# A change to a kernel

A Trainium2 kernel in raw Bass for eight cores. Each change is traced through the code before it is run; then its result is given, and at the end why.

## The inputs

From the reference program:

~~~python
kernel_name = 'mk_sandwich_d1_jaxref_1024_862c37'
def setup_inputs(seed: int = 0):
    np.random.seed(seed)
    _w = jnp.asarray
    def _L0_attn_setup():
        import jax, jax.numpy as jnp
        import numpy as np
        B, T = (4, 4096)
        D_MODEL, N_HEADS = (1024, 16)
        N_SINKS, WINDOW = (4, 512)
        D_HEAD = D_MODEL // N_HEADS
        key = jax.random.key(seed)
        k1, k2, k3, k4, k5 = jax.random.split(key, 5)
        s = D_MODEL ** (-0.5)
        x = jax.random.normal(k1, (B, T, D_MODEL), dtype=jnp.float32)
        Wq = jax.random.normal(k2, (D_MODEL, D_MODEL), dtype=jnp.float32) * s
        Wk = jax.random.normal(k3, (D_MODEL, D_MODEL), dtype=jnp.float32) * s
        Wv = jax.random.normal(k4, (D_MODEL, D_MODEL), dtype=jnp.float32) * s
        Wo = jax.random.normal(k5, (D_MODEL, D_MODEL), dtype=jnp.float32) * s
        return {'x': x, 'Wq': Wq, 'Wk': Wk, 'Wv': Wv, 'Wo': Wo}
    _L0_attn_in = _L0_attn_setup()
    def _L0_ffn_setup():
        import jax, jax.numpy as jnp
        import numpy as np
        def _bitlinear(x, w_latent):
            scale = jax.lax.stop_gradient(jnp.clip(jnp.mean(jnp.abs(w_latent), axis=1, keepdims=True), 1e-05, None))
            tern = jnp.clip(jnp.round(w_latent / scale), -1.0, 1.0)
            w = w_latent + jax.lax.stop_gradient(tern - w_latent)
            return x @ (w * scale).T
        key = jax.random.key(seed)
        ks = jax.random.split(key, 6)
        dim, hidden, rank = (1024, 4096, 16)
        B, S = (4, 4096)
        x = jax.random.normal(ks[0], (B, S, dim), dtype=jnp.float32)
        w_fc = 0.02 * jax.random.normal(ks[1], (hidden, dim), dtype=jnp.float32)
        w_proj = 0.02 * jax.random.normal(ks[2], (dim, hidden), dtype=jnp.float32)
        u = 0.02 * jax.random.normal(ks[3], (hidden, rank), dtype=jnp.float32)
        v = 0.02 * jax.random.normal(ks[4], (rank, dim), dtype=jnp.float32)
        fast_b = jax.random.normal(ks[5], (rank, rank), dtype=jnp.float32)
        gate = jnp.float32(0.05)
        return {'x': x, 'fast_b': fast_b, 'w_fc': w_fc, 'w_proj': w_proj, 'u': u, 'v': v, 'gate': gate}
    _L0_ffn_in = _L0_ffn_setup()
    _d = {
        "L0_attn_x": _L0_attn_in["x"],
        "L0_attn_Wq": _L0_attn_in["Wq"],
        "L0_attn_Wk": _L0_attn_in["Wk"],
        "L0_attn_Wv": _L0_attn_in["Wv"],
        "L0_attn_Wo": _L0_attn_in["Wo"],
        "L0_ffn_fast_b": _L0_ffn_in["fast_b"],
        "L0_ffn_w_fc": _L0_ffn_in["w_fc"],
        "L0_ffn_w_proj": _L0_ffn_in["w_proj"],
        "L0_ffn_u": _L0_ffn_in["u"],
        "L0_ffn_v": _L0_ffn_in["v"],
        "L0_ffn_gate": _L0_ffn_in["gate"],
    }
    _x0 = _d["L0_attn_x"]
    _d["L0_attn_x"] = jax.random.normal(jax.random.fold_in(jax.random.key(seed), 1), (2, 16384, 1024), dtype=_x0.dtype)
    del _x0
    return _d
~~~

## The kernel

This version passes the check below. Parts that the changes do not touch are left out, as marked.

~~~python
import numpy as np
from contextlib import ExitStack
import concourse.bass as bass
import concourse.mybir as mybir
from concourse.bass_utils import run_bass_kernel_spmd
F32 = mybir.dt.float32
BF16 = mybir.dt.bfloat16
FP8 = mybir.dt.float8e4
AF = mybir.ActivationFunctionType
ALU = mybir.AluOpType
AX = mybir.AxisListType
B, T, D = 2, 16384, 1024
HF, R = 4096, 16
NH, DH, SINKS, WIN, CTX = 16, 64, 4, 512, 516
CPB = 4
ACT_TOT = 516
ACT0 = T - ACT_TOT
NACT = ACT_TOT // CPB
NIN = ACT0 // CPB
TOK = NIN + NACT
EPS = 1e-5
NEG = -1.0e9
TT = 512
NTILE = TOK // TT
NSUB = TT // 128
NI = TOK // 128
ROWB = TOK - 256
DCN = D // 128
HCN = HF // 128
OCN = D // 128
NFU = HF // 128
NPU = OCN * 4
NUNIT = NFU + NPU
GRP = 4
NSLOT = 7
AHEAD = 6
NG = 6
GROWS = [128, 128, 128, 128, 128, 5]
CA, CB, CS, CN = 512, 640, 641, 645
T_QUAD = NG + 1
QSTEPS = 17
T_LAST = T_QUAD + 4 * QSTEPS
T_WO = T_LAST + 3
T_NORM = T_WO + 4
STEP_S = {3: 0, 8: 1, 11: 2, 14: 3}
STEP_T = {4: 0, 9: 1, 12: 2, 15: 3}
STEP_O = {7: 0, 10: 1, 13: 2, 16: 3}
def fc_step(j, hc):
    return 4 + 16 * (j - 1) + hc // 4
def proj_step(j, s, half):
    return s if j == 0 else 4 + 16 * (j - 1) + 8 + 2 * s + half
def build_nc():
    nc = bass.Bass("TRN2", target_bir_lowering=False)
    DI = lambda n, s: nc.dram_tensor(n, s, F32, kind="ExternalInput")
    t_x = DI("x", [TOK, D])
    t_ctx = DI("ctx", [CN, D])
    t_mw = DI("mw", [128, WIN])
    t_ms = DI("ms", [NH, SINKS])
    t_cvec = DI("cvec", [128, 8])
    t_id = DI("ident", [128, 128])
    t_wq = DI("wq", [4 * 128, DCN * 256])
    t_wk = DI("wk", [4 * 128, DCN * 256])
    t_wv = DI("wv", [4 * 128, DCN * 256])
    t_wo = DI("wo", [4 * 128, DCN * 256])
    t_wfc = DI("wfc", [HF, D])
    t_wpj = DI("wpj", [D, HF])
    t_u = DI("u", [HF, R])
    t_v = DI("v", [R, D])
    t_fbT = DI("fbT", [R, R])
    t_gate = DI("gate", [R, 1])
    t_xa = nc.dram_tensor("xa", [NACT, D], F32, kind="Internal")
    t_out = nc.dram_tensor("out", [TOK, D], F32, kind="ExternalOutput")
    with ExitStack() as octx:
        sbuf = lambda n, s, dt: octx.enter_context(nc.sbuf_tensor(n, s, dt))
        s_fc = sbuf("Sfc", [128, DCN * HF], BF16)
        s_pj = sbuf("Spj", [128, HCN * D], FP8)
        hsc2 = sbuf("hsc2", [128, NFU], F32)
        oscb = sbuf("oscb", [128, D], F32)
        cvec = sbuf("cvecs", [128, 8], F32)
        identb = sbuf("identb", [128, 128], BF16)
        identf = sbuf("identf", [128, 128], F32)
        r2 = sbuf("r2", [128, HCN * TT], BF16)
        xnT = sbuf("xnT", [128, DCN * TT], BF16)
        xs = [sbuf(f"xs{i}", [128, D], F32) for i in range(2)]
        xn = [sbuf(f"xn{i}", [128, D], BF16) for i in range(2)]
        rpp = [sbuf(f"rpp{i}", [128, TT], F32) for i in range(2)]
        st6 = sbuf("st6", [128, 12], F32)
        s2 = sbuf("s2", [128, 12], F32)
        mv1 = sbuf("mv1", [128, 2 * NI], F32)
        mv2 = sbuf("mv2", [128, 2 * NI], F32)
        lv1 = sbuf("lv1", [128, NI], F32)
        lv2 = sbuf("lv2", [128, NI], F32)
        rs1 = sbuf("rs1", [128, NI], F32)
        rs2 = sbuf("rs2", [128, NI], F32)
        wsum = sbuf("wsum", [128, NUNIT], F32)
        thr = sbuf("thr", [128, NFU + OCN], F32)
        nthr = sbuf("nthr", [128, NFU + OCN], F32)
        rthr = sbuf("rthr", [128, NFU], F32)
        stg = [sbuf(f"stg{i}", [128, D], F32) for i in range(4)]
        with ExitStack() as pctx:
            psb = lambda n, s, dt: pctx.enter_context(nc.sbuf_tensor(n, s, dt))
# ... lines 102 to 107 left out
            us = psb("us", [128, NFU * R], F32)
            gfold = psb("gfold", [16, D], BF16)
            fbTf = psb("fbTf", [16, R], F32)
            fbTg = psb("fbTg", [16, R], F32)
            gatef = psb("gatef", [16, 1], F32)
        with ExitStack() as actx:
            asb = lambda n, s, dt: actx.enter_context(nc.sbuf_tensor(n, s, dt))
            ctxT = asb("ctxT", [128, DCN * CN + 2], BF16)
            wsl = [asb(f"wsl{i}", [128, DCN * 256], BF16) for i in range(2)]
            QA = asb("QA", [128, 256], BF16)
            QB = asb("QB", [128, DCN * NH], BF16)
            KS = asb("KS", [128, DCN * SINKS], BF16)
            VS = asb("VS", [SINKS, D], BF16)
            mask = asb("mask", [128, WIN], BF16)
            msB = asb("msB", [NH, SINKS], F32)
            OT = asb("OT", [128, DCN * NACT + 2], BF16)
# ... lines 124 to 131 left out
            with ExitStack() as lctx:
                lsb = lambda n, s, dt: lctx.enter_context(
                    nc.sbuf_tensor(n, s, dt))
                lrow = lsb("lrow", [128, D], F32)
                lnb = lsb("lnb", [128, D], BF16)
            with ExitStack() as kctx:
                ksb = lambda n, s, dt: kctx.enter_context(
                    nc.sbuf_tensor(n, s, dt))
                KT = ksb("KT", [128, 2 * WIN], BF16)
                Vt = ksb("Vt", [128, 4 * 256], BF16)
                Pb = ksb("Pb", [128, CTX], BF16)
                PT = ksb("PT", [128, 640], BF16)
            with ExitStack() as yctx:
                yB = yctx.enter_context(nc.sbuf_tensor("yB", [1, D], F32))
        fcb = [octx.enter_context(nc.psum_tensor(f"fcb{i}", [128, 512], F32))
               for i in range(3)]
        pjp = octx.enter_context(nc.psum_tensor("pjp", [128, 1024], F32))
        xp = octx.enter_context(nc.psum_tensor("xp", [128, 1024], F32))
        pt = octx.enter_context(nc.psum_tensor("pt", [128, 1024], BF16))
        pjb = [pjp[:, 0:512], pjp[:, 512:1024]]
        xh = [xp[:, 0:512], xp[:, 512:1024]]
        held = [xh[0], xh[1], fcb[0][:], fcb[1][:]]
        tbank = [b.bitcast(BF16) for b in pjb]
        xb = [b.bitcast(BF16) for b in xh]
        v3 = lambda t, w: t[:].rearrange("p (c t) -> p c t", t=w)
        sfc3 = v3(s_fc, HF)
        us3 = v3(us, R)
        xnT3 = v3(xnT, TT)
        eps_p = cvec[:, 3:4]
        vsb = stg[NSLOT - 1][0:16, :]
        xr = stg[0:2]
        yy = stg[2:4]
        ctxT3 = ctxT[:, 0:DCN * CN].rearrange("p (c t) -> p c t", t=CN)
        OT3 = OT[:, 0:DCN * NACT].rearrange("p (c t) -> p c t", t=NACT)
        yA = ctxT[:, 0:2 * D].bitcast(F32)
        xA = ctxT[:, 2 * D:4 * D].bitcast(F32)
        xB = wsl[0][0:1, :].bitcast(F32)
        def spj_cols(n):
            q, k = divmod(n - NFU, 4)
            return s_pj[:].rearrange("p (c o) -> p c o", o=D)[
                :, 8 * k:8 * k + 8, q * 128:q * 128 + 128]
        sem = lambda n: octx.enter_context(nc.semaphore(n))
        d_cst = sem("d_cst")
        d_cv = sem("d_cv")
        d_w = sem("d_w")
        d_stg = [sem(f"d_stg{i}") for i in range(NSLOT)]
        d_xs = [sem("d_xs0"), sem("d_xs1")]
        d_xr = [sem("d_xr0"), sem("d_xr1")]
        d_out = [sem("d_out0"), sem("d_out1")]
        d_row = sem("d_row")
        d_msk = sem("d_msk")
        d_wt = [sem("d_wt0"), sem("d_wt1")]
        d_act = sem("d_act")
        d_xaw = sem("d_xaw")
        a_fbg = sem("a_fbg")
        p_g = sem("p_g")
        a_g = sem("a_g")
        a_abs = sem("a_abs")
        v_thr = sem("v_thr")
        v_us = sem("v_us")
        p_ut = sem("p_ut")
        a_ut = sem("a_ut")
        v_ab = sem("v_ab")
        p_lr = sem("p_lr")
# ... lines 196 to 235 left out
        p_xt = sem("p_xt")
        a_xt = sem("a_xt")
        v_y = sem("v_y")
        v_st = sem("v_st")
# ... lines 240 to 244 left out
        block = octx.enter_context(nc.Block())
        @block.sync
        def _(sync):
            def wload(n):
                if n >= NSLOT:
                    sync.wait_ge(v_ab, n - NSLOT + 1)
                if n < NFU:
                    src = t_wfc[n * 128:(n + 1) * 128, :]
                else:
                    q, k = divmod(n - NFU, 4)
                    src = t_wpj[q * 128:(q + 1) * 128, k * D:(k + 1) * D]
                sync.dma_start(stg[n % NSLOT][:], src).then_inc(
                    d_stg[n % NSLOT], 16)
            def load(dst, i, landed):
                if i >= NI - 2:
                    sync.wait_ge(d_xaw, 32)
                if i == NI - 1:
                    sync.dma_start(dst[:], t_xa[0:128, :]).then_inc(landed,
                                                                    16)
                    return
                sync.dma_start(dst[:], t_x[i * 128:(i + 1) * 128, :]
                               ).then_inc(landed, 16)
                if i == NI - 2:
                    sync.wait_ge(landed, 16 * (i // 2 + 1))
                    sync.dma_start(dst[0:1, :], t_xa[128:129, :]
                                   ).then_inc(landed, 16)
            def after_norm1(i):
                if i + 2 < NI:
                    sync.wait_ge(v_xn, i + 1)
                    load(xs[i % 2], i + 2, d_xs[i % 2])
            def after_norm2(i):
                sync.wait_ge(v_out, i + 1)
                sync.dma_start(t_out[i * 128:(i + 1) * 128, :], yy[i % 2][:]
                               ).then_inc(d_out[i % 2], 16)
                if i + 2 < NI:
                    load(xr[i % 2], i + 2, d_xr[i % 2])
            load(xs[0], 0, d_xs[0])
            wload(0)
            load(xs[1], 1, d_xs[1])
            wload(1)
            sync.dma_start(cvec[:], t_cvec[:, :]).then_inc(d_cv, 16)
            sync.dma_start(vsb, t_v[:, :]).then_inc(d_w, 16)
            for dst, src in [(fbTf, t_fbT), (gatef, t_gate), (identf, t_id)]:
                sync.dma_start(dst[:], src[:, :]).then_inc(d_w, 16)
            wload(2)
            wload(3)
            sync.dma_start(us3, t_u.rearrange("(c p) r -> p c r", p=128)
                           ).then_inc(d_w, 16)
            wload(4)
            after_norm1(0)
            wload(5)
            after_norm1(1)
            sync.wait_ge(p_g, 1)
            for n in range(NSLOT - 1, NUNIT):
                if n == 12:
                    after_norm1(2)
                    after_norm1(3)
                wload(n)
            sync.wait_ge(v_ab, NUNIT)
            load(xr[0], 0, d_xr[0])
            load(xr[1], 1, d_xr[1])
            for j in range(NTILE):
                i = NSUB * j
                if j > 0:
                    after_norm2(i - 1)
                after_norm1(i + 4)
                after_norm2(i)
                after_norm1(i + 5)
                after_norm2(i + 1)
                after_norm1(i + 6)
                after_norm1(i + 7)
                after_norm2(i + 2)
            after_norm2(NI - 1)
            sync.wait_ge(d_out[0], 16 * (NI // 2))
            sync.wait_ge(d_out[1], 16 * (NI // 2))
        @block.gpsimd
        def _(gp):
            def rows(g):
                if g > 0:
                    gp.wait_ge(v_lnr, g)
                gp.dma_start(lrow[0:GROWS[g], :],
                             t_ctx[g * 128:g * 128 + GROWS[g], :]
                             ).then_inc(d_row, 16)
            def weights(m, src):
                gp.dma_start(wsl[m % 2][:], src).then_inc(d_wt[m % 2], 16)
            piece = lambda t, q: t[q * 128:(q + 1) * 128, :]
            gp.dma_start(identb[:], t_id[:, :]).then_inc(d_cst, 16)
            gp.wait_ge(p_un, NUNIT)
            rows(0)
# ... lines 334 to 341 left out
            for q in range(4):
                gp.wait_ge(p_k, 2 * q + 2)
                weights(3 * q + 2, piece(t_wv, q))
                gp.wait_ge(p_q, q + 1)
                weights(3 * q + 3, piece(t_wk, q + 1) if q < 3 else
                        piece(t_wo, 0))
                gp.wait_ge(p_v, 2 * q + 2)
                weights(3 * q + 4, piece(t_wq, q + 1) if q < 3 else
                        piece(t_wo, 1))
            gp.dma_start(xA, t_ctx[CA:CA + 128, :]).then_inc(d_act, 16)
# ... lines 352 to 355 left out
            gp.wait_ge(p_wo, 3)
            gp.dma_start(xB, t_ctx[CB:CB + 1, :]).then_inc(d_act, 16)
            gp.wait_ge(v_att, 1)
            gp.dma_start(t_xa[0:128, :], yA).then_inc(d_xaw, 16)
            gp.wait_ge(v_att, 2)
            gp.dma_start(t_xa[128:129, :], yB[:]).then_inc(d_xaw, 16)
        @block.tensor
        def _(te):
            def turn(i):
                te.wait_ge(v_xn, i + 1)
                if i > 0:
                    te.wait_ge(a_xt, i)
                for dc in range(DCN):
                    tr = te.transpose(pt[:, dc * 128:dc * 128 + 128],
                                      xn[i % 2][:, dc * 128:dc * 128 + 128],
                                      identb[:])
                tr.then_inc(p_xt, 1)
            def fc(j, hc):
                n = HCN * j + hc
                if n > 2:
                    te.wait_ge(v_r2, n - 2)
                if j == 0:
                    te.wait_ge(a_ev, hc + 1)
                if j == 1 and hc < 3:
                    te.wait_ge((a_osc, v_y, v_y)[hc], (2, 5, 7)[hc])
                for dci in range(DCN):
                    mm = te.matmul(
                        fcb[n % 3][:, 0:TT],
                        s_fc[:, dci * HF + hc * 128:dci * HF + hc * 128 + 128],
                        xnT[:, dci * TT:(dci + 1) * TT],
                        start=(dci == 0), stop=(dci == DCN - 1))
                mm.then_inc(p_fc, 1)
            def proj_part(i, half, lo, hi, dst):
                j, s = divmod(i, NSUB)
                for hc in range(lo, hi):
                    if s == 0 and half == 0:
                        te.wait_ge(v_r2, HCN * j + hc + 1)
                    mm = te.matmul(
                        dst,
                        r2[:, hc * TT + s * 128:hc * TT + s * 128 + 128],
                        s_pj[:, hc * D + half * 512:
                             hc * D + half * 512 + 512],
                        start=(hc == 0), stop=(hc == HCN - 1))
                return mm
            def proj(i, half):
                n = 2 * i + half
                if i < NSUB:
                    if i > 1:
                        te.wait_ge(v_y, n - 3)
                    proj_part(i, 1, 0, HCN, pjb[i % 2]).then_inc(p_pj, 2)
                    return
                te.wait_ge(v_y, n - 1)
                proj_part(i, half, 0, HCN, pjb[half]).then_inc(p_pj, 1)
            def ut(g):
                te.wait_ge(v_us, g + 1)
                if g > 0:
                    te.wait_ge(a_ut, g)
                for k in range(GRP):
                    c = ((g % 2) * GRP + k) * R
                    tr = te.transpose(pt[0:16, k * 128:k * 128 + 128],
                                      usd[:, c:c + R], identb[:])
                tr.then_inc(p_ut, 1)
            def low_rank(n):
                g, k = divmod(n, GRP)
                c = ((g % 2) * GRP + k) * 128
                te.wait_ge(a_ut, g + 1)
                for half in range(2):
                    if n > 0:
                        te.wait_ge(v_lr, 2 * (n - 1) + half + 1)
                    te.matmul(xh[half], uTs[0:16, c:c + 128],
                              gfold[0:16, half * 512:half * 512 + 512],
                              start=True, stop=True).then_inc(p_lr, 1)
            def unit(n):
                if n > 1:
                    te.wait_ge(a_ev, n - 1)
                te.wait_ge(v_ab, n + 1)
                for blk in range(DCN):
                    cols = slice(blk * 128, blk * 128 + 128)
                    mm = te.transpose(tbank[n % 2][:, cols],
                                      tern[n % 3][:, cols], identb[:])
                mm.then_inc(p_un, 1)
            def out_scale(q):
                if q == 0:
                    te.wait_ge(v_r2, HCN)
                if q == 4:
                    te.wait_ge(a_osc, 1)
                te.wait_ge(v_thr, NFU // GRP + q + 1)
                te.matmul(fcb[2][:, (q % 4) * 128:(q % 4) * 128 + 128],
                          thr[:, NFU + q:NFU + q + 1].broadcast_to((128, 128)),
                          identf[:], start=True, stop=True).then_inc(p_osc, 1)
            def wt(m):
                te.wait_ge(d_wt[m % 2], 16 * (m // 2 + 1))
                return wsl[m % 2]
# ... lines 449 to 541 left out
            def turn_p(h):
                te.wait_ge(v_pn, h + 1)
                for kc in range(4):
                    te.transpose(xb[0][:, kc * 128:kc * 128 + 128],
                                 Pb[:, kc * 128:kc * 128 + 128], identb[:])
                te.transpose(xb[0][0:SINKS, 512:640], Pb[:, WIN:CTX],
                             identb[:]).then_inc(p_t, 1)
# ... lines 549 to 562 left out
            def row_scores():
                te.wait_ge(a_t, NH)
                for c in range(DCN):
                    mm = te.matmul(xh[0][0:NH, 0:SINKS],
                                   QB[:, c * NH:c * NH + NH],
                                   KS[:, c * 4:c * 4 + 4],
                                   start=(c == 0), stop=(c == DCN - 1))
                mm.then_inc(p_s, 1)
            def row_turn():
                te.wait_ge(v_pn, NH + 1)
                te.transpose(xb[0][0:SINKS, 0:NH], pB[:],
                             identb[0:NH, 0:NH]).then_inc(p_bt, 1)
# ... lines 575 to 582 left out
            def outputs(p):
                w = wt(12 + p)
                if p == 0:
                    te.wait_ge(a_bo, 1)
                if p == 2:
                    te.wait_ge(a_wo, 1)
                cols = slice((p % 2) * 256, (p % 2) * 256 + 256)
                for c in range(DCN):
                    te.matmul(xh[0][:, cols], OT3[:, c, 0:128],
                              w[:, c * 256:c * 256 + 256],
                              start=(c == 0), stop=(c == DCN - 1))
                for c in range(DCN):
                    mm = te.matmul(xh[1][0:1, cols], OT3[:, c, 128:129],
                                   w[:, c * 256:c * 256 + 256],
                                   start=(c == 0), stop=(c == DCN - 1))
                mm.then_inc(p_wo, 1)
            def attend(t):
                if 1 <= t <= NG:
                    ln_turn(t - 1)
                elif T_QUAD <= t < T_LAST:
# ... lines 603 to 611 left out
                    elif s in STEP_T:
                        turn_p(4 * q + STEP_T[s])
                    else:
                        weighted(4 * q + STEP_O[s])
                elif t == T_LAST:
                    row_scores()
                elif t == T_LAST + 1:
                    row_turn()
                elif t == T_LAST + 2:
                    row_weighted()
                elif T_WO <= t < T_WO + 4:
                    outputs(t - T_WO)
            te.wait_ge(d_cst, 16)
            te.wait_ge(a_fbg, 1)
            te.wait_ge(d_w, 80)
            for half in range(2):
                mm = te.matmul(pjb[half][0:16, :], fbTg[:],
                               vsb[:, half * 512:half * 512 + 512],
                               start=True, stop=True)
            mm.then_inc(p_g, 1)
            turn(0)
            turn(1)
            te.wait_ge(a_xt, 2)
            ut(0)
            te.wait_ge(a_ut, 1)
            te.wait_ge(a_g, 1)
            low_rank(0)
            turn(2)
            turn(3)
            te.wait_ge(a_xt, NSUB)
            low_rank(1)
            low_rank(2)
            for n in range(NUNIT):
                if n % GRP == 1 and n + 3 < NFU:
                    ut(n // GRP + 1)
                unit(n)
                if 1 <= n <= HCN:
                    fc(0, n - 1)
                if n + 3 < NFU:
                    low_rank(n + 3)
                if n > NFU and n % GRP == 2:
                    out_scale((n - NFU) // 4)
                if n >= NFU + 16:
                    m = n - NFU - 16
                    if m == 0:
                        te.wait_ge(a_ev, NFU + 16)
                    mm = proj_part(m // 4, 0, m % 4 * 8, m % 4 * 8 + 8,
                                   held[m // 4])
                    if m % 4 == 3:
                        mm.then_inc(p_early, 1)
            te.wait_ge(a_ev, NUNIT)
            for j in range(NTILE):
                i = NSUB * j
                if j > 0:
                    te.wait_ge(a_xt, i + 4)
                    for hc in range(HCN):
                        fc(j, hc)
                        if hc % 4 == 3:
                            attend(fc_step(j, hc))
                for s in range(NSUB):
                    if j > 0:
                        proj(i + s, 0)
                        attend(proj_step(j, s, 0))
                    if j + 1 < NTILE and s == 3:
                        turn(i + 7)
                    proj(i + s, 1)
                    if j + 1 < NTILE and s < 3:
                        turn(i + 4 + s)
                    attend(proj_step(j, s, 1))
        @block.scalar
        def _(sc):
            own = [0]
            def settled(inst):
                own[0] += 1
                inst.then_inc(a_own, 1)
                sc.wait_ge(a_own, own[0])
            def rstd(dst, tmp, var):
                n = var.shape[0]
                settled(sc.activation(tmp, var, AF.Ln, bias=eps_p[0:n, :]))
                return sc.activation(dst, tmp, AF.Exp, scale=-0.5)
            def rstd1(i):
                sc.wait_ge(v_x1, i + 1)
                rstd(rs1[:, i:i + 1], lv1[:, i:i + 1],
                     mv1[:, 2 * i + 1:2 * i + 2]).then_inc(a_x1, 1)
            def rstd2(i):
                sc.wait_ge(v_y2, i + 1)
                rstd(rs2[:, i:i + 1], lv2[:, i:i + 1],
                     mv2[:, 2 * i + 1:2 * i + 2]).then_inc(a_y2, 1)
            def turned(i):
                s = i % NSUB
                sc.wait_ge(p_xt, i + 1)
                sc.activation(xnT3[:, :, s * 128:s * 128 + 128],
                              pt[:].rearrange("p (c t) -> p c t", t=128),
                              AF.Copy).then_inc(a_xt, 1)
            def relu(j, hc):
                n = HCN * j + hc
                if n > 1:
                    sc.wait_ge(v_r2, n - 1)
                sc.wait_ge(p_fc, n + 1)
                sc.activation(rpp[n % 2][:], fcb[n % 3][:, 0:TT], AF.Relu,
                              scale=hsc2[:, hc:hc + 1]).then_inc(a_rl, 1)
            def abssum(n):
                sc.wait_ge(d_stg[n % NSLOT], 16 * (n // NSLOT + 1))
                if n > 0:
                    sc.wait_ge(a_abs, n)
                sc.activation(absd[:], stg[n % NSLOT][:], AF.Abs,
                              accum_out=wsum[:, n:n + 1]).then_inc(a_abs, 1)
            def evac(n):
                sc.wait_ge(p_un, n + 1)
                src = tbank[n % 2].rearrange("p (c t) -> p c t", t=128)
                dst = (sfc3[:, :, n * 128:n * 128 + 128] if n < NFU else
                       spj_cols(n))
                if n < NFU:
                    sc.activation(dst, src, AF.Copy).then_inc(a_ev, 1)
                else:
                    sc.activation(dst, src, AF.Copy,
                                  saturate=False).then_inc(a_ev, 1)
            def out_scale(half):
                sc.wait_ge(p_osc, 4 * half + 4)
                sc.activation(oscb[:, half * 512:half * 512 + 512],
                              fcb[2][:, 0:512], AF.Copy,
                              scale=8.0).then_inc(a_osc, 1)
            def ut_copy(g):
                if g > 1:
                    sc.wait_ge(p_lr, 2 * GRP * (g - 1))
                sc.wait_ge(p_ut, g + 1)
                sc.activation(uTs[0:16, (g % 2) * 512:(g % 2) * 512 + 512],
                              pt[0:16, 0:512], AF.Copy).then_inc(a_ut, 1)
            def norm_rstd(g, n):
                sc.wait_ge(v_lst, g + 1)
                rstd(ars[0:n, g:g + 1], alv[0:n, g:g + 1],
                     amv[0:n, 2 * g + 1:2 * g + 2]).then_inc(a_lrs, 1)
            def ln_turned(g):
                n = GROWS[g]
                sc.wait_ge(p_lt, g + 1)
                sc.activation(
                    ctxT3[:, :, g * 128:g * 128 + n],
                    xb[g % 2].rearrange("p (c t) -> p c t", t=128)[:, :, 0:n],
                    AF.Copy).then_inc(a_lt, 1)
# ... lines 751 to 777 left out
            def scores(h):
                sc.wait_ge(v_mx, h + 1)
                sc.activation(Pb[:], xp[:, 0:CTX], AF.Exp, scale=0.125,
                              bias=nmx[:, 1:2],
                              accum_out=nmx[:, 2:3]).then_inc(a_e, 1)
            def turn_p(h):
                sc.wait_ge(p_t, h + 1)
                sc.activation(PT[:, 0:512], xb[0][:, 0:512], AF.Copy)
                sc.activation(PT[0:SINKS, 512:640], xb[0][0:SINKS, 512:640],
                              AF.Copy).then_inc(a_t, 1)
            def weighted(h):
                if h % 2 == 1:
                    sc.wait_ge(p_o, h + 1)
                    sc.activation(OT3[:, h // 2, 0:128], xh[1][:, 128:256],
                                  AF.Copy).then_inc(a_o, 1)
            def row_scores():
                sc.wait_ge(v_mx, NH + 1)
                sc.activation(sB[:, 4:8], sB[:, 0:4], AF.Exp, scale=0.125,
                              bias=nmx[0:NH, 1:2],
                              accum_out=nmx[0:NH, 2:3]).then_inc(a_e, 1)
            def row_turn():
                sc.wait_ge(p_bt, 1)
                sc.activation(pBT[:], xb[0][0:SINKS, 0:NH],
                              AF.Copy).then_inc(a_bt, 1)
# ... lines 802 to 809 left out
            def outputs(p):
                if p % 2 == 1:
                    cols = slice((p // 2) * 512, (p // 2) * 512 + 512)
                    sc.wait_ge(p_wo, p + 1)
                    sc.activation(yA[:, cols], xh[0], AF.Copy)
                    sc.activation(yB[:, cols], xh[1][0:1, :],
                                  AF.Copy).then_inc(a_wo, 1)
            def attend(t):
# ... lines 818 to 822 left out
                elif t < T_LAST:
# ... lines 824 to 832 left out
                    elif s in STEP_T:
                        turn_p(4 * q + STEP_T[s])
                    else:
                        weighted(4 * q + STEP_O[s])
                elif t == T_LAST:
                    row_scores()
                elif t == T_LAST + 1:
                    row_turn()
                elif t == T_LAST + 2:
                    row_weighted()
                elif t < T_WO + 4:
                    outputs(t - T_WO)
                elif t == T_NORM:
                    norm_rstd(NG, 128)
                elif t == T_NORM + 1:
                    norm_rstd(NG + 1, 1)
            sc.wait_ge(d_cv, 16)
            abssum(0)
            rstd1(0)
            sc.wait_ge(d_w, 80)
            sc.activation(fbTg[:], fbTf[:], AF.Copy,
                          scale=gatef[0:16, 0:1]).then_inc(a_fbg, 1)
            abssum(1)
            rstd1(1)
            turned(0)
            abssum(2)
            sc.wait_ge(p_g, 1)
            sc.activation(gfold[:], pjp[0:16, :], AF.Copy,
                          scale=0.5).then_inc(a_g, 1)
            abssum(3)
            turned(1)
            ut_copy(0)
            rstd1(2)
            rstd1(3)
            abssum(4)
            turned(2)
            abssum(5)
            turned(3)
            for n in range(NUNIT):
                if n + AHEAD < NUNIT:
                    abssum(n + AHEAD)
                if n % GRP == 1 and n + 3 < NFU:
                    ut_copy(n // GRP + 1)
                evac(n)
                if n == NFU + 15:
                    out_scale(0)
                if 1 <= n <= HCN:
                    relu(0, n - 1)
            out_scale(1)
            for j in range(NTILE):
                i = NSUB * j
                more = j + 1 < NTILE
                if j > 0:
                    for hc in range(HCN):
                        relu(j, hc)
                        if hc == 3:
                            rstd2(i - 1)
                        if hc % 4 == 3:
                            attend(fc_step(j, hc))
                for s in range(NSUB):
                    if more and s < 3:
                        rstd1(i + 4 + s)
                        if s == 2:
                            rstd1(i + 7)
                    if j > 0:
                        attend(proj_step(j, s, 0))
                    if more:
                        turned(i + 4 + s)
                    if s < 3:
                        rstd2(i + s)
                    attend(proj_step(j, s, 1))
            rstd2(NI - 1)
        @block.vector
        def _(ve):
            own = [0]
            def settled(inst):
                own[0] += 1
                inst.then_inc(v_own, 1)
                ve.wait_ge(v_own, own[0])
            def norm1(i):
                ve.wait_ge(d_xs[i % 2], 16 * (i // 2 + 1)
                           + (16 if i == NI - 2 else 0))
                ve.bn_stats(st6[:, 0:6], xs[i % 2][:, 0:512])
                settled(ve.bn_stats(st6[:, 6:12], xs[i % 2][:, 512:1024]))
                ve.bn_aggr(mv1[:, 2 * i:2 * i + 2], st6[:]).then_inc(v_x1, 1)
                ve.wait_ge(a_x1, i + 1)
                if i > 1:
                    ve.wait_ge(p_xt, i - 1)
                ve.tensor_scalar(xn[i % 2][:], xs[i % 2][:],
                                 mv1[:, 2 * i:2 * i + 1], rs1[:, i:i + 1],
                                 ALU.subtract, ALU.mult).then_inc(v_xn, 1)
            def scaled(i, half):
                n = 2 * i + half
                cols = slice(512 * half, 512 * half + 512)
                if half == 0 and i > 1:
                    ve.wait_ge(d_out[i % 2], 16 * (i // 2))
                if i < NSUB and half == 0:
                    src = held[i]
                    ve.wait_ge(p_early, i + 1)
                else:
                    src = pjb[i % 2] if i < NSUB else pjb[half]
                    ve.wait_ge(p_pj, n + 1)
                ve.tensor_tensor(yy[i % 2][:, cols], src, oscb[:, cols],
                                 ALU.mult).then_inc(v_y, 1)
                ve.wait_ge(v_y, n + 1)
                if half == 0 and i > 0:
                    ve.wait_ge(v_y2, i)
                ve.bn_stats(s2[:, 6 * half:6 * half + 6],
                            yy[i % 2][:, cols]).then_inc(v_st, 1)
            def stats2(i):
                ve.wait_ge(v_st, 2 * i + 2)
                ve.bn_aggr(mv2[:, 2 * i:2 * i + 2], s2[:]).then_inc(v_y2, 1)
            def norm2(i):
                ve.wait_ge(a_y2, i + 1)
                settled(ve.tensor_scalar(yy[i % 2][:], yy[i % 2][:],
                                         mv2[:, 2 * i:2 * i + 1],
                                         rs2[:, i:i + 1],
                                         ALU.subtract, ALU.mult))
            def plus_x(i):
                ve.wait_ge(d_xr[i % 2], 16 * (i // 2 + 1)
                           + (16 if i == NI - 2 else 0))
                ve.tensor_tensor(yy[i % 2][:], yy[i % 2][:], xr[i % 2][:],
                                 ALU.add).then_inc(v_out, 1)
            def square(j, hc):
                n = HCN * j + hc
                ve.wait_ge(a_rl, n + 1)
                ve.tensor_tensor(r2[:, hc * TT:(hc + 1) * TT],
                                 fcb[n % 3][:, 0:TT], rpp[n % 2][:],
                                 ALU.mult).then_inc(v_r2, 1)
            def group(g):
                ve.wait_ge(a_abs, GRP * g + GRP)
                c = slice(GRP * g, GRP * g + GRP)
                if g < NFU // GRP:
                    settled(ve.tensor_scalar(thr[:, c], wsum[:, c], 0.5 / D,
                                             0.5e-5, ALU.mult, ALU.max))
                    ve.tensor_scalar(nthr[:, c], thr[:, c], -1.0, None,
                                     ALU.mult)
                    ve.tensor_tensor(hsc2[:, c], thr[:, c], thr[:, c],
                                     ALU.mult).then_inc(v_thr, 1)
                    settled(ve.reciprocal(rthr[:, c], thr[:, c]))
                    if g > 1:
                        ve.wait_ge(p_ut, g - 1)
                    ve.tensor_tensor(
                        usd[:, (g % 2) * GRP * R:(g % 2 + 1) * GRP * R
                            ].rearrange("p (c r) -> p c r", r=R),
                        us3[:, c, :],
                        rthr[:, c].unsqueeze(2).broadcast_to((128, GRP, R)),
                        ALU.mult).then_inc(v_us, 1)
                else:
                    q = NFU + g - NFU // GRP
                    settled(ve.reduce_sum(thr[:, q:q + 1], wsum[:, c],
                                          axis=AX.X))
                    settled(ve.tensor_scalar(thr[:, q:q + 1], thr[:, q:q + 1],
                                             0.5 / HF, 0.5e-5, ALU.mult,
                                             ALU.max))
                    ve.tensor_scalar(nthr[:, q:q + 1], thr[:, q:q + 1], -1.0,
                                     None, ALU.mult).then_inc(v_thr, 1)
                ve.wait_ge(v_thr, g + 1)
            def cut(n):
                g = n // GRP
                if n % GRP == 0 and n >= NFU:
                    group(g)
                c = n if n < NFU else NFU + g - NFU // GRP
                if n > 2:
                    ve.wait_ge(p_un, n - 2)
                if n > 1:
                    ve.wait_ge(v_ab, n - 1)
                if n < NFU:
                    for half in range(2):
                        cols = slice(half * 512, half * 512 + 512)
                        ve.wait_ge(p_lr, 2 * n + half + 1)
                        ve.scalar_tensor_tensor(
                            below[n % 2][:, cols], stg[n % NSLOT][:, cols],
                            nthr[:, c:c + 1], xh[half], ALU.is_lt,
                            ALU.subtract).then_inc(v_lr, 1)
                    ve.wait_ge(v_lr, 2 * n + 2)
                else:
                    settled(ve.tensor_scalar(below[n % 2][:],
                                             stg[n % NSLOT][:],
                                             nthr[:, c:c + 1], None,
                                             ALU.is_lt))
                ve.scalar_tensor_tensor(tern[n % 3][:], stg[n % NSLOT][:],
                                        thr[:, c:c + 1], below[n % 2][:],
                                        ALU.is_gt,
                                        ALU.subtract).then_inc(v_ab, 1)
            def stats(g, src):
                n = src.shape[0]
                ve.bn_stats(ast6[0:n, 0:6], src[:, 0:512])
                settled(ve.bn_stats(ast6[0:n, 6:12], src[:, 512:1024]))
                ve.bn_aggr(amv[0:n, 2 * g:2 * g + 2],
                           ast6[0:n, :]).then_inc(v_lst, 1)
                ve.wait_ge(a_lrs, g + 1)
# ... lines 1025 to 1046 left out
            def row_scores():
# ... lines 1048 to 1055 left out
                ve.wait_ge(a_e, NH + 1)
                settled(ve.reciprocal(nmx[0:NH, 3:4], nmx[0:NH, 2:3]))
                ve.tensor_scalar(pB[:], sB[:, 4:8], nmx[0:NH, 3:4], None,
                                 ALU.mult).then_inc(v_pn, 1)
            def residual(k, y, x):
                n = y.shape[0]
                g = NG + k
                ve.wait_ge(a_wo, 2)
                stats(g, y)
                settled(ve.tensor_scalar(y, y, amv[0:n, 2 * g:2 * g + 1],
                                         ars[0:n, g:g + 1], ALU.subtract,
                                         ALU.mult))
                ve.wait_ge(d_act, 16 * (k + 1))
                ve.tensor_tensor(y, y, x, ALU.add).then_inc(v_att, 1)
            def attend(t):
                if t < NG:
                    ln(t)
                elif T_QUAD <= t < T_LAST:
                    q, s = divmod(t - T_QUAD, QSTEPS)
                    if s in STEP_S:
                        scores(4 * q + STEP_S[s])
                elif t == T_LAST:
                    row_scores()
                elif t == T_NORM:
                    residual(0, yA, xA)
                elif t == T_NORM + 1:
                    residual(1, yB[:], xB)
            norm1(0)
            norm1(1)
            ve.wait_ge(d_w, 80)
            group(0)
            norm1(2)
            norm1(3)
            cut(0)
            cut(1)
            for n in range(NUNIT):
                if n + 2 < NUNIT:
                    cut(n + 2)
                if n % GRP == 1 and n + 3 < NFU:
                    group(n // GRP + 1)
                if 1 <= n <= HCN:
                    square(0, n - 1)
            for j in range(NTILE):
                i = NSUB * j
                more = j + 1 < NTILE
                if j > 0:
                    for hc in range(HCN):
                        square(j, hc)
                        if hc == 1:
                            scaled(i - 1, 1)
                        elif hc == 2:
                            stats2(i - 1)
                        elif hc == 4:
                            norm2(i - 1)
                        elif hc == 5:
                            plus_x(i - 1)
                        if hc % 4 == 3:
                            attend(fc_step(j, hc))
                for s in range(NSUB):
                    if more and s < 3:
                        norm1(i + 4 + s)
                        if s == 2:
                            norm1(i + 7)
                    if j == 0 and s == 0:
                        ve.wait_ge(a_osc, 2)
                    scaled(i + s, 0)
# ... lines 1122 to 1127 left out
                    if s < 3:
                        norm2(i + s)
                        plus_x(i + s)
            scaled(NI - 1, 1)
            stats2(NI - 1)
            norm2(NI - 1)
            plus_x(NI - 1)
    return nc
def _stage_inputs(L0_attn_x, Wq, Wk, Wv, Wo, fast_b, w_fc, w_proj, u, v, gate):
    x = np.ascontiguousarray(np.asarray(L0_attn_x, dtype=np.float32))
    def _stw(W):
        W = np.asarray(W, np.float32)
        return np.ascontiguousarray(
            W.reshape(DCN, 128, 4, 256).transpose(2, 1, 0, 3).reshape(
                512, DCN * 256))
    shared = {
        "wq": _stw(Wq),
        "wk": _stw(Wk),
        "wv": _stw(Wv),
        "wo": _stw(Wo),
        "wfc": np.ascontiguousarray(np.asarray(w_fc, np.float32)),
        "wpj": np.ascontiguousarray(np.asarray(w_proj, np.float32)),
        "u": np.ascontiguousarray(np.asarray(u, np.float32)),
        "v": np.ascontiguousarray(np.asarray(v, np.float32)),
        "fbT": np.ascontiguousarray(np.asarray(fast_b, np.float32).T),
        "gate": np.full((R, 1), np.asarray(gate, np.float32), np.float32),
        "cvec": np.tile(np.array([[1.0, 0.5, -0.5, EPS, 2.0, -1.0, 0, 0]],
                                 np.float32), (128, 1)),
        "ident": np.eye(128, dtype=np.float32),
    }
    in_maps = []
    for core in range(8):
        beta, i = divmod(core, CPB)
        m = dict(shared)
        inact = x[beta, NIN * i:NIN * (i + 1)]
        lo = T - WIN + 128 * i
        act, one = x[beta, lo:lo + 128], x[beta, ACT0 + i:ACT0 + i + 1]
        m["x"] = np.ascontiguousarray(np.concatenate(
            [inact[:ROWB], one, inact[ROWB:], act], axis=0))
        m["ctx"] = np.ascontiguousarray(np.concatenate(
            [x[beta, T - WIN:T], act, one, x[beta, 0:SINKS]], axis=0))
        jw = np.arange(WIN)[None, :]
        rr = 128 * i + np.arange(128)[:, None]
        m["mw"] = np.where(jw <= rr, 0.0, NEG).astype(np.float32)
        cs = np.arange(SINKS)[None, :]
        m["ms"] = np.ascontiguousarray(np.broadcast_to(
            np.where(cs <= i, 0.0, NEG).astype(np.float32), (NH, SINKS)))
        in_maps.append(m)
    return in_maps
# ... lines 1177 to 1195 left out
~~~

## The check

Each version is built for the chip and then run in the instruction-level simulator with its race detector on. The run must end, and the outputs must be finite and agree with the reference within bounds. A version can fail by a data race, a semaphore race, a deadlock, NaN or inf, wrong values, a read of memory that it has not written, or a refusal by the build. The simulator fills memory that was never written with NaN and refuses most reads of bytes that still belong to an earlier tile. The race detector takes semaphore waits and drains, with what follows from them, as order. Queue order serves between TensorE's matmuls and transposes, except in the row-tile case below; on another engine it does not order a compute instruction's write after an earlier compute instruction's read, whatever the distance. It also counts as data races, when nothing orders them, two engines on one PSUM bank and 32-partition quadrant, reads included; two matmuls from different row tiles of one tiling mode into one bank and quadrant; and two Pool instructions in which different Q7 cores both read or both write the same 16 partitions, the cores being counted from each operand's start partition. A wait on an engine's compute instruction covers its earlier compute instructions. Most reads of SBUF or PSUM bytes last written under another tensor's name are refused, padding included.

## Change 1, to the kernel above

~~~diff
--- before.py
+++ after.py
@@ -64,7 +64,7 @@
     t_wo = DI("wo", [4 * 128, DCN * 256])
     t_wfc = DI("wfc", [HF, D])
     t_wpj = DI("wpj", [D, HF])
-    t_u = DI("u", [HF, R])
+    t_u = DI("u", [128, NFU * R])
     t_v = DI("v", [R, D])
     t_fbT = DI("fbT", [R, R])
     t_gate = DI("gate", [R, 1])
@@ -159,6 +159,8 @@
         xnT3 = v3(xnT, TT)
         eps_p = cvec[:, 3:4]
         vsb = stg[NSLOT - 1][0:16, :]
+        x0 = [r2[:, 2 * D * k:2 * D * k + 2 * D].bitcast(F32)
+              for k in range(2)]
         xr = stg[0:2]
         yy = stg[2:4]
         ctxT3 = ctxT[:, 0:DCN * CN].rearrange("p (c t) -> p c t", t=CN)
@@ -174,6 +176,8 @@
         d_cst = sem("d_cst")
         d_cv = sem("d_cv")
         d_w = sem("d_w")
+        d_us = sem("d_us")
+        d_x0 = sem("d_x0")
         d_stg = [sem(f"d_stg{i}") for i in range(NSLOT)]
         d_xs = [sem("d_xs0"), sem("d_xs1")]
         d_xr = [sem("d_xr0"), sem("d_xr1")]
@@ -265,11 +269,12 @@
                 sync.dma_start(dst[:], t_x[i * 128:(i + 1) * 128, :]
                                ).then_inc(landed, 16)
                 if i == NI - 2:
-                    sync.wait_ge(landed, 16 * (i // 2 + 1))
+                    sync.wait_ge(landed, 16 * (i // 2 + (landed is not
+                                                         d_xs[0])))
                     sync.dma_start(dst[0:1, :], t_xa[128:129, :]
                                    ).then_inc(landed, 16)
             def after_norm1(i):
-                if i + 2 < NI:
+                if i + 2 < NI and i > 3:
                     sync.wait_ge(v_xn, i + 1)
                     load(xs[i % 2], i + 2, d_xs[i % 2])
             def after_norm2(i):
@@ -282,23 +287,19 @@
             wload(0)
             load(xs[1], 1, d_xs[1])
             wload(1)
-            sync.dma_start(cvec[:], t_cvec[:, :]).then_inc(d_cv, 16)
-            sync.dma_start(vsb, t_v[:, :]).then_inc(d_w, 16)
-            for dst, src in [(fbTf, t_fbT), (gatef, t_gate), (identf, t_id)]:
-                sync.dma_start(dst[:], src[:, :]).then_inc(d_w, 16)
             wload(2)
+            sync.dma_start(x0[0], t_x[256:384, :]).then_inc(d_x0, 16)
             wload(3)
-            sync.dma_start(us3, t_u.rearrange("(c p) r -> p c r", p=128)
-                           ).then_inc(d_w, 16)
+            sync.dma_start(us[:], t_u[:, :]).then_inc(d_us, 16)
+            sync.dma_start(x0[1], t_x[384:512, :]).then_inc(d_x0, 16)
             wload(4)
-            after_norm1(0)
             wload(5)
-            after_norm1(1)
+            sync.dma_start(identf[:], t_id[:, :]).then_inc(d_us, 16)
             sync.wait_ge(p_g, 1)
             for n in range(NSLOT - 1, NUNIT):
                 if n == 12:
-                    after_norm1(2)
-                    after_norm1(3)
+                    load(xs[0], 4, d_xs[0])
+                    load(xs[1], 5, d_xs[1])
                 wload(n)
             sync.wait_ge(v_ab, NUNIT)
             load(xr[0], 0, d_xr[0])
@@ -365,6 +366,8 @@
                 te.wait_ge(v_xn, i + 1)
                 if i > 0:
                     te.wait_ge(a_xt, i)
+                if i == 3:
+                    te.wait_ge(a_ut, 1)
                 for dc in range(DCN):
                     tr = te.transpose(pt[:, dc * 128:dc * 128 + 128],
                                       xn[i % 2][:, dc * 128:dc * 128 + 128],
@@ -408,6 +411,7 @@
                 proj_part(i, half, 0, HCN, pjb[half]).then_inc(p_pj, 1)
             def ut(g):
                 te.wait_ge(v_us, g + 1)
+                te.wait_ge(a_xt, NSUB if g > 0 else 3)
                 if g > 0:
                     te.wait_ge(a_ut, g)
                 for k in range(GRP):
@@ -623,32 +627,28 @@
                     outputs(t - T_WO)
             te.wait_ge(d_cst, 16)
             te.wait_ge(a_fbg, 1)
-            te.wait_ge(d_w, 80)
+            te.wait_ge(d_w, 48)
             for half in range(2):
                 mm = te.matmul(pjb[half][0:16, :], fbTg[:],
                                vsb[:, half * 512:half * 512 + 512],
                                start=True, stop=True)
             mm.then_inc(p_g, 1)
-            turn(0)
-            turn(1)
-            te.wait_ge(a_xt, 2)
+            for i in range(3):
+                turn(i)
             ut(0)
-            te.wait_ge(a_ut, 1)
             te.wait_ge(a_g, 1)
             low_rank(0)
-            turn(2)
             turn(3)
+            low_rank(1)
             te.wait_ge(a_xt, NSUB)
-            low_rank(1)
-            low_rank(2)
             for n in range(NUNIT):
-                if n % GRP == 1 and n + 3 < NFU:
-                    ut(n // GRP + 1)
+                if n + 2 < NFU:
+                    low_rank(n + 2)
                 unit(n)
                 if 1 <= n <= HCN:
                     fc(0, n - 1)
-                if n + 3 < NFU:
-                    low_rank(n + 3)
+                if n % GRP == 1 and n + 3 < NFU:
+                    ut(n // GRP + 1)
                 if n > NFU and n % GRP == 2:
                     out_scale((n - NFU) // 4)
                 if n >= NFU + 16:
@@ -846,38 +846,42 @@
                     norm_rstd(NG, 128)
                 elif t == T_NORM + 1:
                     norm_rstd(NG + 1, 1)
+            sc.dma_start(cvec[:], t_cvec[:, :]).then_inc(d_cv, 16)
+            sc.dma_start(fbTf[:], t_fbT[:, :]).then_inc(d_w, 16)
+            sc.dma_start(gatef[:], t_gate[:, :]).then_inc(d_w, 16)
+            sc.dma_start(vsb, t_v[:, :]).then_inc(d_w, 16)
             sc.wait_ge(d_cv, 16)
+            rstd1(0)
             abssum(0)
-            rstd1(0)
-            sc.wait_ge(d_w, 80)
+            sc.wait_ge(d_w, 48)
             sc.activation(fbTg[:], fbTf[:], AF.Copy,
                           scale=gatef[0:16, 0:1]).then_inc(a_fbg, 1)
+            rstd1(1)
             abssum(1)
-            rstd1(1)
             turned(0)
             abssum(2)
+            rstd1(2)
+            abssum(3)
+            turned(1)
             sc.wait_ge(p_g, 1)
             sc.activation(gfold[:], pjp[0:16, :], AF.Copy,
                           scale=0.5).then_inc(a_g, 1)
-            abssum(3)
-            turned(1)
+            turned(2)
             ut_copy(0)
-            rstd1(2)
             rstd1(3)
             abssum(4)
-            turned(2)
+            turned(3)
             abssum(5)
-            turned(3)
             for n in range(NUNIT):
                 if n + AHEAD < NUNIT:
                     abssum(n + AHEAD)
-                if n % GRP == 1 and n + 3 < NFU:
-                    ut_copy(n // GRP + 1)
                 evac(n)
                 if n == NFU + 15:
                     out_scale(0)
                 if 1 <= n <= HCN:
                     relu(0, n - 1)
+                if n % GRP == 1 and n + 3 < NFU:
+                    ut_copy(n // GRP + 1)
             out_scale(1)
             for j in range(NTILE):
                 i = NSUB * j
@@ -910,15 +914,20 @@
                 inst.then_inc(v_own, 1)
                 ve.wait_ge(v_own, own[0])
             def norm1(i):
-                ve.wait_ge(d_xs[i % 2], 16 * (i // 2 + 1)
-                           + (16 if i == NI - 2 else 0))
-                ve.bn_stats(st6[:, 0:6], xs[i % 2][:, 0:512])
-                settled(ve.bn_stats(st6[:, 6:12], xs[i % 2][:, 512:1024]))
+                if i in (2, 3):
+                    src = x0[i - 2]
+                    ve.wait_ge(d_x0, 16 * (i - 1))
+                else:
+                    src = xs[i % 2][:]
+                    ve.wait_ge(d_xs[i % 2], 16 * (i // 2 + (i < 2))
+                               + (16 if i == NI - 2 else 0))
+                ve.bn_stats(st6[:, 0:6], src[:, 0:512])
+                settled(ve.bn_stats(st6[:, 6:12], src[:, 512:1024]))
                 ve.bn_aggr(mv1[:, 2 * i:2 * i + 2], st6[:]).then_inc(v_x1, 1)
                 ve.wait_ge(a_x1, i + 1)
                 if i > 1:
                     ve.wait_ge(p_xt, i - 1)
-                ve.tensor_scalar(xn[i % 2][:], xs[i % 2][:],
+                ve.tensor_scalar(xn[i % 2][:], src,
                                  mv1[:, 2 * i:2 * i + 1], rs1[:, i:i + 1],
                                  ALU.subtract, ALU.mult).then_inc(v_xn, 1)
             def scaled(i, half):
@@ -1082,19 +1091,19 @@
                     residual(1, yB[:], xB)
             norm1(0)
             norm1(1)
-            ve.wait_ge(d_w, 80)
+            norm1(2)
+            ve.wait_ge(d_us, 32)
             group(0)
-            norm1(2)
             norm1(3)
             cut(0)
             cut(1)
             for n in range(NUNIT):
                 if n + 2 < NUNIT:
                     cut(n + 2)
+                if 1 <= n <= HCN:
+                    square(0, n - 1)
                 if n % GRP == 1 and n + 3 < NFU:
                     group(n // GRP + 1)
-                if 1 <= n <= HCN:
-                    square(0, n - 1)
             for j in range(NTILE):
                 i = NSUB * j
                 more = j + 1 < NTILE
@@ -1147,7 +1156,8 @@
         "wo": _stw(Wo),
         "wfc": np.ascontiguousarray(np.asarray(w_fc, np.float32)),
         "wpj": np.ascontiguousarray(np.asarray(w_proj, np.float32)),
-        "u": np.ascontiguousarray(np.asarray(u, np.float32)),
+        "u": np.ascontiguousarray(np.asarray(u, np.float32).reshape(
+            NFU, 128, R).transpose(1, 0, 2).reshape(128, NFU * R)),
         "v": np.ascontiguousarray(np.asarray(v, np.float32)),
         "fbT": np.ascontiguousarray(np.asarray(fast_b, np.float32).T),
         "gate": np.full((R, 1), np.asarray(gate, np.float32), np.float32),
~~~

### Trace

1. The diff, hunk by hunk.
- `t_u` becomes `[128, NFU * R]`.
- New `x0[0]`, `x0[1]`: fp32 views of `r2` columns 0:2048 and 2048:4096.
- New semaphores `d_us`, `d_x0`.
- `load`: the wait at `i == NI - 2` drops by 16 for `d_xs[0]`. `after_norm1` acts only for `i > 3`.
- Sync prologue: `cvec`, `vsb`, `fbTf`, `gatef` leave; rows 2 and 3 go to `x0` on `d_x0`; `us` and `identf` go on `d_us`; at `n == 12` two bare loads into `xs[0]`, `xs[1]`.
- Tensor `turn(3)` waits `a_ut >= 1`; `ut` waits `a_xt`.
- Tensor prologue: `d_w >= 48`, three turns before `ut(0)`; `low_rank(n + 2)` leads each trip, `ut` moves late.
- Scalar issues four DMAs (`d_cv`, `d_w`), reorders its prologue, and moves `ut_copy` late.
- Vector `norm1` reads `x0` for i = 2, 3 and recounts `d_xs`.
- Vector prologue: `norm1(2)` before `d_us >= 32`; `group` after `square`.
- Host: `u` is restaged partition-major.

2. Constants. `NIN` = 15868/4 = 3967, `NACT` = 129, `TOK` = 4096, `NI` = 32, `NTILE` = 8, `NFU` = 32, `NUNIT` = 64. `stg` is built with four entries while `stg[NSLOT - 1]` indexes 6; lines 102 to 107, left out, lie between the two and are not guessed at.

3. The semaphore `d_x0`. Sync issues, in order:
- `sync.dma_start(x0[0], t_x[256:384, :]).then_inc(d_x0, 16)`
- `wload(3)`, which has no wait because 3 < `NSLOT`
- the `us` DMA
- `sync.dma_start(x0[1], t_x[384:512, :]).then_inc(d_x0, 16)`

No `wait_ge` stands between the two `d_x0` DMAs, so both can be in flight together. Vector's `norm1(2)` runs `ve.wait_ge(d_x0, 16 * (i - 1))` with i = 2, which is `d_x0 >= 16`. `norm1(3)` waits for 32.

Does 16 prove that `x0[0]` has landed? The Trainium skill, "DMA: Bandwidth & Descriptors", states that each of up to 16 DMA engines adds its own 1, that completion is not first-in-first-out per issuing engine, and that with two DMAs in flight on one semaphore the later one's early completions can fill the count for the earlier one. So 10 increments from the first DMA and 6 from the second also make 16. Vector itself gates nothing on the sync queue between the two issues. The wait for 16 can be met by different increments, on every schedule. This is a semaphore race, and `bn_stats` on `x0[0]` is unordered behind it. The wait for 32 needs both DMAs and is sound.

4. The other semaphores.
- `d_us`: two DMAs, one printed wait, `d_us >= 32`, the full count.
- `d_w`: three DMAs, both printed waits at 48, the full count.
- `d_cv`: one DMA, wait 16.
- `identf` is read by tensor `out_scale` after `v_thr >= 9`, which vector raises after its `d_us >= 32` wait.
- `us3` is first read in `group(0)`, just after that wait.

5. Counts on `d_xs`. `d_xs[0]` now receives rows 0 (16), 4 (32), 6 (48), and so on to 30. The wait `16 * (i // 2 + (i < 2))` gives 16 at i = 0, 32 at i = 4, 48 at i = 6. At i = 30 it gives 240 + 16 = 256. The loads are row 0 plus rows 4 to 30, 1 + 14 = 15 loads, 240, and the patch row makes 256. Sync's `16 * (15 + False)` = 240 agrees. For `d_xr[0]` the term is `True`, giving 256 as before. `d_xs[1]` receives rows 1, 5, ..., 31, 15 loads, and the wait at i = 31 is 240. `after_norm1(i + 4)` at j = 0 waits `v_xn >= 5` and loads row 6. Every count is reachable.

6. The bare loads at `n == 12`. The waits `v_xn >= 3` and `v_xn >= 4` went with `after_norm1(2)` and `after_norm1(3)`. Can row 4 overwrite `xs[0]` under `norm1(0)`? `wload(7)` waits `v_ab >= 1`, and `wload(11)` waits `v_ab >= 5`. `cut(0)` follows all four `norm1` calls on vector, and a wait on an engine's compute instruction covers its earlier compute instructions. The overwrite is ordered, and so are the new increments against the waits for 16.

7. `x0` inside `r2`. Each view is 2048 bf16 columns, 4096 bytes, 1024 fp32, matching a row of `t_x`. The DMA writes under the name `r2`. Columns 0:4096 are `hc` 0 to 7 of `r2`. `square(0, 0)` writes there after `norm1(2)` and `norm1(3)` on the same engine, where queue order does not order a write after a read. It waits `a_rl >= 1`. `relu(0, 0)` waits `p_fc >= 1`. `fc(0, 0)` follows `turn(3)`, which waits `v_xn >= 4`, raised by the last reader of `x0[1]`. That chain closes it.

8. The bank `pt`.
- `turn(1)` waits `a_xt >= 1` and `turn(2)` waits 2.
- `ut(0)` waits `a_xt >= 3`, after `turned(2)` has read.
- `turn(3)` waits `a_ut >= 1`, after `ut_copy(0)` has read.
- `ut(1)` waits `a_xt >= 4` and `a_ut >= 1`; `ut(7)` waits `a_ut >= 7`.

Each write follows the last scalar read.

9. Cycles in the prologue. Vector's `norm1(2)` needs `a_x1 >= 3` and `p_xt >= 1`. Scalar's `rstd1(2)` follows `turned(0)` and needs `v_x1 >= 3`, raised before that wait. `turn(0)` follows the `p_g` matmul, which needs `a_fbg`, raised after `abssum(0)` and `d_w >= 48`. `group(0)` needs `a_abs >= 4`, and `abssum(3)` precedes `turned(1)`. `ut_copy(0)` needs `ut(0)`, which needs `v_us >= 1` from `group(0)`. `rstd1(3)` comes next, then `norm1(3)`, `turn(3)` and `turned(3)`. No cycle forms.

10. Cycles in the unit loop.
- Trip 0: tensor `low_rank(2)` needs `v_lr >= 4` from `cut(1)`, in the vector prologue. Scalar `abssum(6)` needs `wload(6)`, gated on `p_g`.
- Trip 1: `low_rank(3)` needs `cut(2)` (vector trip 0). `ut(1)` needs `v_us >= 2` from `group(1)`, after `cut(3)` and `square(0, 0)`. `cut(3)` needs `p_lr >= 8` and `p_un >= 1`, both already issued. `group(1)` needs `a_abs >= 8`, from scalar trip 1.
- Trip 2: `low_rank(4)` needs `a_ut >= 2`, from `ut_copy(1)` at the end of scalar trip 1.
- Trip 5: `ut_copy(2)` waits `p_lr >= 8`, covering the readers of its `uTs` half.
- Trip 25: the last `ut(7)`; trip 29: the last `low_rank(31)`.

All resolve.

11. Values and operands. The restaged `u` has element (p, c·16 + r) = u[c·128 + p, r], the old `(c p) r -> p c r` layout. The scalar-queue DMAs are fp32 to fp32, with no cast. `vsb` is overwritten by `wload(6)` only after `p_g >= 1`. `evac(0)` reads `tbank[0]` written by `unit(0)`, which follows `te.wait_ge(a_g, 1)`. The partly left-out attention code is not judged here.

12. Weighing. Steps 4 to 11 close on printed waits. Step 3 stays open: `d_x0 >= 16` stands against two unordered DMAs of 16 each. It is met early in the prologue, at `norm1(2)`, before the read of `x0[0]` that it fails to guard. A data race on `x0[0]` would follow from the same fault but comes second. The forecast is a semaphore race on `d_x0`.

Verdict before the run: it fails with a semaphore race (chance of passing: 5 in 100).

### Result

The version failed with a semaphore race.

~~~text
SemaphoreRace: DVE (I-8853) waits for semaphore $104 d_x0 >= 16, which can be met by SP (I-51) (incremented it to 16) and also by SP (I-54) (incremented it to 32): on hardware the wait may pass after either.
~~~

## Trying a fix

Step 3 found this fault. The wait of DVE (I-8853), `d_x0 >= 16` on $104, is the one in `norm1(2)`; SP (I-51) loads row 2 and SP (I-54) row 3. A repair needs one semaphore per load, each waited for at 16; `d_us` and `d_w` are already waited for in full.

~~~diff
--- before.py
+++ after.py
@@ -178,5 +178,5 @@
         d_w = sem("d_w")
         d_us = sem("d_us")
-        d_x0 = sem("d_x0")
+        d_x0 = [sem("d_x00"), sem("d_x01")]
         d_stg = [sem(f"d_stg{i}") for i in range(NSLOT)]
         d_xs = [sem("d_xs0"), sem("d_xs1")]
@@ -289,8 +289,8 @@
             wload(1)
             wload(2)
-            sync.dma_start(x0[0], t_x[256:384, :]).then_inc(d_x0, 16)
+            sync.dma_start(x0[0], t_x[256:384, :]).then_inc(d_x0[0], 16)
             wload(3)
             sync.dma_start(us[:], t_u[:, :]).then_inc(d_us, 16)
-            sync.dma_start(x0[1], t_x[384:512, :]).then_inc(d_x0, 16)
+            sync.dma_start(x0[1], t_x[384:512, :]).then_inc(d_x0[1], 16)
             wload(4)
             wload(5)
@@ -917,5 +917,5 @@
                 if i in (2, 3):
                     src = x0[i - 2]
-                    ve.wait_ge(d_x0, 16 * (i - 1))
+                    ve.wait_ge(d_x0[i - 2], 16)
                 else:
                     src = xs[i % 2][:]
~~~

Each `x0` half now has its own semaphore with a single DMA of 16, so a wait for 16 can be met only by the load it guards. Both counts are reachable and both DMAs are issued without a new wait, so no cycle is added. One more semaphore is taken, which is likely within those available. The remaining risk is a fault that the first one hid, in the moved `pt` work or the `r2` overlap, but the printed chains close there. Chance of passing: 91 in 100.

The patched version passed the check.

The run confirms the separate semaphores and, for this check, the moved `pt` work and the `r2` overlap; the patched version was not run on a chip. The patch cures the fault and gives up only one more semaphore: both loads can still be in flight together, and the rest of the change stays. No second place to mend shows in the printed lines. One semaphore per load is not the only possible repair, as the try has it: a wait for 32 in `norm1(2)`, or a wait for the first load before the second is issued, would also settle which increments meet the wait, but each makes something wait for longer. Neither was run.

## Why change 1 failed

The rule comes from the Trainium skill, "DMA: Bandwidth & Descriptors": on a semaphore that two DMAs in flight share, the later one's early completions can fill the earlier one's count. Before the change, rows 2 and 3 went to separate semaphores, `d_xs[0]` and `d_xs[1]`, each issued after `sync.wait_ge(v_xn, i + 1)`. A chip could be harmed too: `bn_stats` could read stale partitions of `x0[0]` (not run for this kernel).

The trace in hindsight. Step 3 decided it and holds. The counts of step 5 recompute to 256 and 240, and the trips of step 10 to 25 and 29. Step 2 left `stg[NSLOT - 1]` to left-out lines; the patched version passes with the same indexing. That version differs from the failing one only in `d_x0`, so the check found no fault in what steps 4 to 11 closed. The data race on `x0[0]` named in step 12 goes with the same repair.

To carry over. When a change puts two DMAs on one semaphore, look at every wait for less than the full sum. Such a wait is sound only if each increment it does not count is ordered after the wait, or after the increments that it counts. Issue order on one queue gives neither. Where neither order holds, add one of them, wait for the full sum, or give each load its own semaphore.
